# A change to a kernel

A Trainium2 kernel in raw Bass. Each change is traced through the code before it is run; then its result is given, and at the end why.

## The inputs

From the reference program:

~~~python
kernel_name = 'mk_adj_resnorm_d2_adj_r2_0b3b0b'
_drawn_inputs = setup_inputs
def setup_inputs(seed: int=0):
    np.random.seed(seed)
    _w = jnp.asarray
    def _rec_inputs():
        import jax
        import jax.numpy as jnp
        _gk = jax.random.key(seed)
        x = -0.0005207 + 1.001 * jax.random.normal(jax.random.fold_in(_gk, 1), (4096, 128), jnp.float32)
        _w = (1.0 + jnp.arange(4096, dtype=jnp.float32)) ** (-0.5)
        _w = _w / _w.mean()
        _pij = jnp.clip(0.000976562 * _w[:, None] * _w[None, :], 0.0, 1.0)
        _a = jax.random.uniform(jax.random.fold_in(_gk, 2), (4096, 4096)) < _pij
        _a = jnp.logical_or(_a, jnp.eye(4096, dtype=bool))
        _af = _a.astype(jnp.float32)
        _af = _af * jax.random.uniform(jax.random.fold_in(_gk, 3), (4096, 4096), jnp.float32, 0.05, 1)
        adj = _af
        return (x, adj)
    x, adj = _rec_inputs()
    def _L0_gnn_setup():
        import jax, jax.numpy as jnp
        import numpy as np
        N, F_IN, F_OUT = (4096, 128, 128)
        key = jax.random.key(seed)
        k1, k2, k3, k4 = jax.random.split(key, 4)
        X = jax.random.normal(k1, (N, F_IN), dtype=jnp.float32)
        A = jax.random.uniform(k2, (N, N), dtype=jnp.float32)
        W = jax.random.normal(k3, (F_OUT, F_IN), dtype=jnp.float32) * (1.0 / np.sqrt(F_IN))
        b = jax.random.normal(k4, (F_OUT,), dtype=jnp.float32) * 0.01
        return {'X': X, 'A': A, 'W': W, 'b': b}
    _L0_gnn_all = _L0_gnn_setup()
    _L0_gnn_in = {k: v for k, v in _L0_gnn_all.items() if k in ('W', 'b')}
    del _L0_gnn_all
    def _L1_gnn_setup():
        import jax, jax.numpy as jnp
        import numpy as np
        N = 4096
        F_IN = 128
        F_OUT = 128
        key = jax.random.key(seed)
        k_x, k_adj, k_kernel, k_bias, k_beta = jax.random.split(key, 5)
        x = jax.random.normal(k_x, (N, F_IN), dtype=jnp.float32)
        adj = jax.random.uniform(k_adj, (N, N), dtype=jnp.float32)
        limit = float(np.sqrt(6.0 / (F_IN + F_OUT)))
        kernel = jax.random.uniform(k_kernel, (F_IN, F_OUT), dtype=jnp.float32, minval=-limit, maxval=limit)
        bias = 0.01 * jax.random.normal(k_bias, (F_OUT,), dtype=jnp.float32)
        beta = 0.01 * jax.random.normal(k_beta, (N,), dtype=jnp.float32)
        return {'x': x, 'adj': adj, 'kernel': kernel, 'bias': bias, 'beta': beta}
    _L1_gnn_all = _L1_gnn_setup()
    _L1_gnn_in = {k: v for k, v in _L1_gnn_all.items() if k in ('kernel', 'bias', 'beta')}
    del _L1_gnn_all
    return {'x': x, 'adj': adj, 'L0_gnn_W': _L0_gnn_in['W'], 'L0_gnn_b': _L0_gnn_in['b'], 'L1_gnn_kernel': _L1_gnn_in['kernel'], 'L1_gnn_bias': _L1_gnn_in['bias'], 'L1_gnn_beta': _L1_gnn_in['beta']}
def setup_inputs(seed=0):
    import zlib
    import numpy as np
    out = dict(_drawn_inputs(seed))
    spreads = {}
    factors = {'L0_gnn_b': 5.583, 'L1_gnn_bias': 7.002, 'L1_gnn_beta': 8.0}
    for name, (base, spread) in spreads.items():
        noise = np.random.default_rng([zlib.crc32(name.encode()), seed]).standard_normal(out[name].shape)
        drawn = base * np.exp(spread * noise) if base else spread * noise
        out[name] = jnp.asarray(drawn.astype(out[name].dtype))
    for name, factor in factors.items():
        out[name] = (out[name] * factor).astype(out[name].dtype)
    return out
~~~

## The kernel

This version passes the check below.

~~~python
from contextlib import ExitStack
import concourse.bass as bass
from concourse import mybir
N = 4096
F = 128
P = 128
NP = 8
B = N // NP
T = B // P
HALF = T // 2 * B
SLOTS = 12
STAGING_SLOTS = 4
RESULT_SLOTS = 3
KEEP = 4
AHEAD = 3
NATIVE = [0, 1, 2, 3, 4, 7]
NHI, NLO = 4, 4
EPS = 1e-5
TINY = 1.2e-38
LAST = NP - 1
FINAL = [I for I in range(LAST) if LAST - I <= KEEP] + [I for I in range(LAST) if LAST - I > KEEP]
STORES = 2
class Use:
    def __init__(self, J, I):
        self.J, self.I, self.native = J, I, J in NATIVE
class Load:
    def __init__(self, J, I, degree_pos):
        self.J, self.I, self.degree_pos = J, I, degree_pos
        self.waits = {}
def layer0_uses():
    stages = []
    for t in range(LAST):
        first = list(range(min(2, t - 1))) if t > 1 else []
        late = [t - 2, t - 1] if t == LAST - 1 else []
        rest = [J for J in range(t) if J not in first + late]
        stages.append([Use(J, t) for J in first] + [Use(t - 1, I) for I in range(t - 1, -1, -1)] + [Use(J, t) for J in rest])
    t = LAST
    stages.append([Use(J, t - 1) for J in late] + [Use(t - 1, I) for I in range(t - 1, -1, -1)])
    behind = [Use(J, t) for J in (5, 6, 0, 1)]
    final = [Use(t, I) for I in FINAL]
    closing = [Use(J, t) for J in (2, 3, 4, 7)]
    return stages, behind, final, closing
def layer0_loads():
    stages = []
    for t in range(NP):
        loads = [Load(J, t, J) for J in range(t)]
        again = [Load(t - 1, I, None) for I in range(t - 1, -1, -1) if t - 1 - I > KEEP]
        loads = loads[:2] + again + loads[2:]
        loads += [Load(J, t, J) for J in range(t, NP)]
        stages.append(loads)
    again = [Load(LAST, I, None) for I in FINAL if LAST - I > KEEP]
    return stages, again
def degree_count(t, pos):
    return (NP - 1) * t + max(pos, 1)
def place_blocks():
    stages, behind, final, closing = layer0_uses()
    load_stages, again = layer0_loads()
    uses = [u for stage in stages for u in stage] + behind + final + closing
    loads = [l for st in load_stages for l in st] + again
    native = split = 0
    for n, u in enumerate(uses):
        u.position = n
        if u.native:
            u.index, native = native, native + 1
        else:
            u.index, split = split, split + 1
    reuse = [Use(J, LAST) for J in range(NP)]
    for J, u in enumerate(reuse):
        u.native, u.index, u.position = False, split + J, len(uses) + J
    next_panel = [Load(J, LAST - 1, None) for J in range(NP)]
    position_of = {(u.J, u.I): u.position for u in uses + reuse}
    staging_from = next(u.position for u in uses if not u.native) - AHEAD
    results_from = final[0].position
    until = {}
    for n in range(SLOTS + STAGING_SLOTS + RESULT_SLOTS):
        until[n] = len(uses) + NP + 1 if n < SLOTS else staging_from if n < SLOTS + STAGING_SLOTS else results_from
    free = [(s, {}) for s in sorted(until, reverse=True)]
    held, dropped, queue = {}, [], uses + reuse
    taken = {n: 0 for n in until}
    position = 0
    staging_waits = {"native": 0, "degrees": 0}
    for n, l in enumerate(loads + next_panel):
        drops = l.degree_pos is not None and l.J - l.I > KEEP
        last_use = next((u.position for u in stages[l.I + 1]), 0) if drops else position_of[(l.J, l.I)]
        if n >= len(loads):
            last_use = len(uses) + NP
        while True:
            fits = [f for f in free if last_use < until[f[0]]]
            if fits:
                break
            if dropped and dropped[0].degree_pos >= 1:
                d = dropped.pop(0)
                free.append((d.slot, {"degrees": degree_count(d.I, d.degree_pos)}))
                continue
            u = queue[position]
            b = held[(u.J, u.I)]
            u.load = b
            position += 1
            if u.I == LAST and u in uses:
                continue
            waits = {"native": u.index + 1} if u.native else {"split": 2 * u.index + 2}
            if b.degree_pos is not None:
                waits["degrees"] = degree_count(b.I, b.degree_pos)
            free.append((b.slot, waits))
            del held[(u.J, u.I)]
        free.remove(fits[0])
        l.slot, l.waits = fits[0]
        l.number, l.position = n, position
        taken[l.slot] += 1
        l.arrived = 16 * taken[l.slot]
        if SLOTS <= l.slot < SLOTS + STAGING_SLOTS and l.degree_pos is not None:
            staging_waits["degrees"] = max(staging_waits["degrees"], degree_count(l.I, l.degree_pos))
        if drops:
            dropped.append(l)
        else:
            held[(l.J, l.I)] = l
    for u in queue[position:]:
        u.load = held[(u.J, u.I)]
    staging_waits["native"] = sum(u.native for u in uses[:staging_from])
    return stages, behind, final, closing, load_stages, again, reuse, next_panel, split, staging_waits
def two_gnn_layers(nc, x, adj, w0t, b0, w1, b1, beta, out):
    f32, f32r = mybir.dt.float32, mybir.dt.float32r
    ALU, ACT = mybir.AluOpType, mybir.ActivationFunctionType
    stages, behind, final, closing, load_stages, again, reuse, next_panel, splits0, staging_waits = place_blocks()
    ring = [l.slot for l in next_panel]
    arrived1 = [l.arrived for l in next_panel]
    ctx = ExitStack()
    with ctx:
        def sb(name, shape, dt=f32):
            return ctx.enter_context(nc.sbuf_tensor(name, shape, dt))
        def sem(name):
            return ctx.enter_context(nc.semaphore(name))
        blocks = sb("blocks", [P, SLOTS, T * B])
        feat = sb("feat", [P, NP, T * F])
        split_y = [J for J in range(NP) if J not in NATIVE]
        hi_y, lo_y = (sb(n, [P, len(split_y), T * F], f32r) for n in ("hi_y", "lo_y"))
        with nc.sbuf_tensor("result_slots", [P, RESULT_SLOTS, T * B], f32) as result_slots:
            pass
        hi_x, lo_x = (sb(n, [P, len(NATIVE), T * F], f32r) for n in ("hi_x", "lo_x"))
        scaled = sb("scaled", [P, len(NATIVE), T * F])
        with nc.sbuf_tensor("staging_slots", [P, STAGING_SLOTS, T * B], f32) as staging_slots:
            pass
        hi_a = sb("hi_a", [P, NHI, HALF], f32r)
        lo_a = sb("lo_a", [P, NLO, HALF], f32r)
        work = sb("work", [P, T * B])
        part = work[:, :]
        z = work[:, 0:2 * B].rearrange("p (s c) -> p s c", s=2)
        agg = work[:, 2 * B:4 * B].rearrange("p (s c) -> p s c", s=2)
        w0_sb, w1_sb = sb("w0_sb", [F, F]), sb("w1_sb", [F, F])
        b0_sb, b1_sb = sb("b0_sb", [P, T * F]), sb("b1_sb", [P, T * F])
        ident, ident_r = sb("ident", [P, P]), sb("ident_r", [P, P], f32r)
        self_f = sb("self_f", [P, T * F])
        biased = sb("biased", [P, T * F])
        ones = sb("ones", [P, 1])
        neg_half = sb("neg_half", [P, T])
        beta_sb, rowsum = sb("beta_sb", [P, NP * T]), sb("rowsum", [P, NP * T])
        dinv = sb("dinv", [P, NP * T])
        scale = sb("scale", [P, NP * T])
        positive, clamped, power = sb("positive", [P, T]), sb("clamped", [P, T]), sb("power", [P, T])
        scale4, beta4 = sb("scale4", [P, T]), sb("beta4", [P, T])
        stats, meanvar = sb("stats", [P, T, 6]), sb("meanvar", [P, T, 2])
        eps, zeros = sb("eps", [P, T]), sb("zeros", [P, T])
        vareps, rstd = sb("vareps", [P, T]), sb("rstd", [P, T])
        negmean, shift = sb("negmean", [P, T]), sb("shift", [P, T])
        bank = [ctx.enter_context(nc.psum_tensor(f"bank{i}", [P, B], f32)) for i in range(NP)]
        block_in = [sem(f"block_in{s}") for s in range(SLOTS + STAGING_SLOTS + RESULT_SLOTS)]
        x_in = [sem(f"x_in{t}") for t in range(NP)]
        consts_in = sem("consts_in")
        ident_zero, consts_set, ident_done, ident_r_done = (sem(n) for n in ("ident_zero", "consts_set", "ident_done", "ident_r_done"))
        degrees = sem("degrees")
        folded = sem("folded")
        rowsum_ready = sem("rowsum_ready")
        rowsum_saved = sem("rowsum_saved")
        pool_step, vec_step, act_step = sem("pool_step"), sem("vec_step"), sem("act_step")
        dinv_ready = sem("dinv_ready")
        y_ready = sem("y_ready")
        hi_ready, lo_ready = sem("hi_ready"), sem("lo_ready")
        half_used = sem("half_used")
        native_used = sem("native_used")
        agg_ready = sem("agg_ready")
        proj_ready, proj_read = sem("proj_ready"), sem("proj_read")
        var_ready, rstd_ready = sem("var_ready"), sem("rstd_ready")
        normed = sem("normed")
        hi_x_ready = sem("hi_x_ready")
        x1_ready = sem("x1_ready")
        self_ready = sem("self_ready")
        biased_ready = sem("biased_ready")
        scale_set = sem("scale_set")
        stored = [sem(f"stored{i}") for i in range(STORES)]
        x_v = x.rearrange("(b p k) f -> b p (k f)", b=NP, p=P)
        out_v = out.rearrange("(b p k) f -> b p (k f)", b=NP, p=P)
        adj_flat = adj.rearrange("i j p c -> (i j p c)")
        x1_order = FINAL + [LAST]
        def slot_of(n):
            if n < SLOTS:
                return blocks[:, n, :]
            n -= SLOTS
            return staging_slots[:, n, :] if n < STAGING_SLOTS else result_slots[:, n - STAGING_SLOTS, :]
        def hi(J):
            return hi_x[:, NATIVE.index(J), :] if J in NATIVE else hi_y[:, split_y.index(J), :]
        def lo(J):
            return lo_x[:, NATIVE.index(J), :] if J in NATIVE else lo_y[:, split_y.index(J), :]
        def split_of(s, J):
            return splits0 + NP * s + J
        def columns(s):
            if isinstance(s, int):
                return slice(s * T, (s + 1) * T)
            return bass.ds(s * T, T)
        def arrival(s, J):
            if isinstance(s, int) and s == 0:
                return reuse[J].load.slot, reuse[J].load.arrived
            return ring[J], arrived1[J] + (s - 1) * 16
        block = ctx.enter_context(nc.Block())
        @block.sync
        def _(sync):
            def load(l):
                if "degrees" in l.waits:
                    sync.wait_ge(degrees, l.waits["degrees"])
                if "native" in l.waits:
                    sync.wait_ge(native_used, l.waits["native"])
                if "split" in l.waits:
                    sync.wait_ge(lo_ready, l.waits["split"])
                sync.dma_start(slot_of(l.slot), adj[LAST - l.I, LAST - l.J, :, :]).then_inc(block_in[l.slot], 16)
            for t in range(NP):
                for n, l in enumerate(load_stages[t]):
                    load(l)
                    if n == NP - 3:
                        sync.dma_start(feat[:, LAST - t, :], x_v[LAST - t, :, :]).then_inc(x_in[t], 16)
            for l in again + next_panel:
                load(l)
            with sync.Fori(0, NP // 2 - 1) as r:
                for u in range(2):
                    s = 2 * r + (2 + u)
                    for J in range(NP):
                        start = sync.snap((s * NP + (LAST - J)) * (P * T * B))
                        source = adj_flat[bass.ds(start, P * T * B)].rearrange("(p c) -> p c", p=P)
                        sync.wait_ge(lo_ready, 2 * split_of(s - 1, J) + 2)
                        sync.dma_start(blocks[:, ring[J], :], source).then_inc(block_in[ring[J]], 16)
        @block.gpsimd
        def _(pool):
            nc.gpsimd.memset(ident[:, :], 0.0).then_inc(ident_zero, 1)
            nc.gpsimd.memset(ones[:, :], 1.0).then_inc(consts_set, 1)
            nc.gpsimd.memset(neg_half[:, :], -0.5).then_inc(consts_set, 1)
            nc.gpsimd.memset(eps[:, :], EPS).then_inc(consts_set, 1)
            nc.gpsimd.memset(zeros[:, :], 0.0).then_inc(consts_set, 1)
            pool.wait_ge(ident_zero, 1)
            nc.gpsimd.affine_select(out=ident[:, :], in_=ident[:, :], compare_op=ALU.not_equal, fill=1.0,
                                    base=0, pattern=[[-1, P]], channel_multiplier=1).then_inc(ident_done, 1)
            pool.wait_ge(consts_set, 4)
            for t in range(NP):
                pool.wait_ge(rowsum_saved, t + 1)
                cols = columns(LAST - t)
                nc.gpsimd.tensor_scalar(clamped[:, :], rowsum[:, cols], 1.0, TINY, ALU.add, ALU.max).then_inc(pool_step, 1)
                nc.gpsimd.tensor_scalar(positive[:, :], rowsum[:, cols], 1.0, 0.0, ALU.add, ALU.is_gt).then_inc(pool_step, 1)
                pool.wait_ge(pool_step, 3 * t + 2)
                nc.gpsimd.tensor_tensor(power[:, :], clamped[:, :], neg_half[:, :], ALU.pow).then_inc(pool_step, 1)
                pool.wait_ge(pool_step, 3 * t + 3)
                nc.gpsimd.tensor_tensor(dinv[:, cols], power[:, :], positive[:, :], ALU.mult).then_inc(dinv_ready, 1)
            def deviation(e):
                steps = 3 * NP + 3 * e
                pool.wait_ge(var_ready, e + 1)
                nc.gpsimd.tensor_tensor(vareps[:, :], meanvar[:, :, 1], eps[:, :], ALU.add).then_inc(pool_step, 1)
                nc.gpsimd.tensor_tensor(negmean[:, :], zeros[:, :], meanvar[:, :, 0], ALU.subtract).then_inc(pool_step, 1)
                if not isinstance(e, int) or e >= 1:
                    pool.wait_ge(normed, e)
                pool.wait_ge(pool_step, steps + 2)
                nc.gpsimd.tensor_tensor(rstd[:, :], vareps[:, :], neg_half[:, :], ALU.pow).then_inc(pool_step, 1)
                pool.wait_ge(pool_step, steps + 3)
                nc.gpsimd.tensor_tensor(shift[:, :], negmean[:, :], rstd[:, :], ALU.mult).then_inc(rstd_ready, 1)
            deviation(0)
            with pool.Fori(1, NP) as e:
                deviation(e)
            with pool.Fori(0, NP) as s:
                pool.wait_ge(x1_ready, NP)
                pool.wait_ge(proj_read, s + NP)
                nc.gpsimd.tensor_tensor(biased[:, :], feat[:, s, :], b1_sb[:, :], ALU.add).then_inc(biased_ready, 1)
                deviation(s + NP)
        @block.scalar
        def _(act):
            for dst, src in ((w0_sb, w0t), (w1_sb, w1), (b0_sb, b0), (b1_sb, b1), (beta_sb, beta)):
                act.dma_start(dst[:, :], src).then_inc(consts_in, 16)
            act.wait_ge(ident_done, 1)
            nc.scalar.activation(ident_r[:, :], ident[:, :], ACT.Copy).then_inc(ident_r_done, 1)
            def hi_half(q, h, slot, count):
                if h == 0:
                    act.wait_ge(block_in[slot], count)
                if not isinstance(q, int) or 2 * q + h >= NHI:
                    act.wait_ge(half_used, 2 * q + h - (NHI - 1))
                buf = (2 * hi_half.static + h) % NHI
                nc.scalar.activation(hi_a[:, buf, :], slot_of(slot)[:, h * HALF:(h + 1) * HALF], ACT.Copy).then_inc(hi_ready, 1)
            def hi_use(u, halves=(0, 1)):
                hi_half.static = u.index
                for h in halves:
                    hi_half(u.index, h, u.load.slot, u.load.arrived)
            def copy_out(e, bank_of, buf):
                if not isinstance(e, int) or e >= 2:
                    act.wait_ge(proj_ready, e - 1)
                else:
                    act.wait_ge(dinv_ready, NP)
                nc.scalar.activation(agg[:, buf, :], bank_of[:, :], ACT.Copy).then_inc(agg_ready, 1)
            act.wait_ge(native_used, staging_waits["native"])
            act.wait_ge(degrees, staging_waits["degrees"])
            for u in [u for stage in stages for u in stage] + behind:
                if not u.native:
                    hi_use(u)
            def normalise(e, dst, buf):
                act.wait_ge(rstd_ready, e + 1)
                for k in range(T):
                    last = nc.scalar.activation(dst[:, k * F:(k + 1) * F], z[:, buf, k * F:(k + 1) * F], ACT.Identity,
                                                bias=shift[:, k:k + 1], scale=rstd[:, k:k + 1])
                last.then_inc(normed, 1)
            def normalise0(e):
                I = x1_order[e]
                normalise(e, feat[:, LAST - I, :], e % 2)
                act.wait_ge(normed, e + 1)
                nc.scalar.activation(hi(I), feat[:, LAST - I, :], ACT.Copy).then_inc(hi_x_ready, 1)
            for n, u in enumerate(final):
                act.wait_ge(native_used, u.index + 1)
                copy_out(n, bank[u.I], n % 2)
                if n >= 1:
                    normalise0(n - 1)
            normalise0(NP - 2)
            def layer1_step(s, parity, first=False):
                for J in range(NP):
                    slot, count = arrival(s, J)
                    q = split_of(s, J)
                    hi_half.static = splits0 + J
                    hi_half(q, 0, slot, count)
                    if J == 1:
                        if first:
                            act.wait_ge(native_used, closing[-1].index + 1)
                        else:
                            act.wait_ge(half_used, 2 * split_of(s, 0))
                        copy_out(s + NP - 1, bank[LAST] if first else bank[1 - parity], 1 - parity)
                    hi_half(q, 1, slot, count)
                    if J == 4:
                        normalise0(LAST) if first else normalise(s - 1 + NP, z[:, 1 - parity, :], 1 - parity)
                    if J == 5:
                        nc.scalar.activation(beta4[:, :], beta_sb[:, columns(s)], ACT.Copy).then_inc(act_step, 1)
                        act.wait_ge(act_step, s + 1)
                        for k in range(T):
                            last = nc.scalar.activation(self_f[:, k * F:(k + 1) * F], feat[:, s, k * F:(k + 1) * F],
                                                        ACT.Copy, scale=beta4[:, k:k + 1])
                        last.then_inc(self_ready, 1)
                    if J == 6 and not first and not (isinstance(s, int) and s == 0):
                        store(s - 1, 1 - parity)
            def store(s, buf):
                act.wait_ge(normed, s + NP + 1)
                act.dma_start(out_v[s, :, :], z[:, buf, :]).then_inc(stored[buf], 16)
            act.wait_ge(consts_in, 80)
            layer1_step(0, 0, first=True)
            layer1_step(1, 1)
            with act.Fori(0, NP // 2 - 1) as r:
                layer1_step(2 * r + 2, 0)
                layer1_step(2 * r + 3, 1)
            act.wait_ge(half_used, 2 * split_of(NP, 0))
            copy_out(2 * NP - 1, bank[1], 1)
            normalise(2 * NP - 1, z[:, 1, :], 1)
            store(LAST, 1)
            act.wait_ge(stored[0], 16 * (NP // 2))
            act.wait_ge(stored[1], 16 * (NP // 2))
        @block.vector
        def _(vec):
            steps = [0, 0]
            def link(instruction):
                instruction.then_inc(vec_step, 1)
                steps[0] += 1
                vec.wait_ge(vec_step, steps[0] + steps[1])
            def degree(l):
                if l.degree_pos == 0:
                    return
                vec.wait_ge(block_in[l.slot], l.arrived)
                if l.degree_pos == 1:
                    other = load_stages[l.I][0]
                    vec.wait_ge(block_in[other.slot], other.arrived)
                    first = slot_of(other.slot)
                else:
                    vec.wait_ge(degrees, degree_count(l.I, l.degree_pos) - 1)
                    first = part
                nc.vector.tensor_tensor(part, first, slot_of(l.slot), ALU.add).then_inc(degrees, 1)
            def lo_half(q, h, slot, static):
                vec.wait_ge(hi_ready, 2 * q + h + 1)
                if not isinstance(q, int) or 2 * q + h >= NLO:
                    vec.wait_ge(half_used, 2 * q + h - (NLO - 1))
                hi_part = hi_a[:, (2 * static + h) % NHI, :].bitcast(f32)
                nc.vector.tensor_tensor(lo_a[:, (2 * static + h) % NLO, :], slot_of(slot)[:, h * HALF:(h + 1) * HALF],
                                        hi_part, ALU.subtract).then_inc(lo_ready, 1)
            def lo_use(u):
                for h in range(2):
                    lo_half(u.index, h, u.load.slot, u.index)
            def fold(t):
                vec.wait_ge(degrees, degree_count(t, NP - 1))
                link(nc.vector.tensor_tensor(part[:, 0:2 * B], part[:, 0:2 * B], part[:, 2 * B:4 * B], ALU.add))
                nc.vector.tensor_tensor(part[:, 0:B], part[:, 0:B], part[:, B:2 * B], ALU.add).then_inc(folded, 1)
            def save_rowsum(t):
                vec.wait_ge(rowsum_ready, t + 1)
                nc.vector.tensor_copy(rowsum[:, columns(LAST - t)], bank[LAST][:, 0:T]).then_inc(rowsum_saved, 1)
            def scale_features(t):
                vec.wait_ge(x_in[t], 16)
                vec.wait_ge(dinv_ready, t + 1)
                y = scaled[:, NATIVE.index(t), :] if t in NATIVE else part[:, 0:T * F]
                for k in range(T):
                    last = nc.vector.tensor_scalar(y[:, k * F:(k + 1) * F], feat[:, LAST - t, k * F:(k + 1) * F],
                                                   dinv[:, columns(LAST - t)][:, k:k + 1], None, ALU.mult)
                if t in NATIVE:
                    last.then_inc(y_ready, 1)
                else:
                    link(last)
                    link(nc.vector.tensor_copy(hi(t), y))
                    nc.vector.tensor_tensor(lo(t), y, hi(t).bitcast(f32), ALU.subtract).then_inc(y_ready, 1)
                if t == 0:
                    vec.wait_ge(consts_in, 80)
                vec.wait_ge(y_ready, t + 1)
                link(nc.vector.tensor_tensor(feat[:, LAST - t, :], feat[:, LAST - t, :], b0_sb[:, :], ALU.add))
            def residual(e, proj_bank, features, factor, buf, next_scale=None):
                if not isinstance(e, int) or e >= 1:
                    vec.wait_ge(rstd_ready, e)
                if not isinstance(e, int) or e >= 2:
                    vec.wait_ge(normed, e - 1)
                vec.wait_ge(proj_ready, e + 1)
                for k in range(T):
                    last = nc.vector.scalar_tensor_tensor(z[:, buf, k * F:(k + 1) * F], proj_bank[:, k * F:(k + 1) * F],
                                                          factor[:, k:k + 1], features[:, k * F:(k + 1) * F],
                                                          ALU.mult, ALU.add)
                last.then_inc(proj_read, 1)
                vec.wait_ge(proj_read, e + 1)
                for k in range(T):
                    last = nc.vector.bn_stats(stats[:, k, :], z[:, buf, k * F:(k + 1) * F])
                link(last)
                if next_scale is not None:
                    nc.vector.tensor_copy(scale4[:, :], scale[:, columns(next_scale)]).then_inc(scale_set, 1)
                for k in range(T):
                    last = nc.vector.bn_aggr(meanvar[:, k, :], stats[:, k, :])
                last.then_inc(var_ready, 1)
            def residual0(e):
                I = x1_order[e]
                residual(e, bank[I], feat[:, LAST - I, :], dinv[:, columns(LAST - I)], e % 2)
            def split0(e):
                I = x1_order[e]
                vec.wait_ge(hi_x_ready, e + 1)
                nc.vector.tensor_tensor(lo(I), feat[:, LAST - I, :], hi(I).bitcast(f32), ALU.subtract).then_inc(x1_ready, 1)
            vec.wait_ge(consts_set, 1)
            early = []
            for t in range(NP):
                pending = [u for u in stages[t] if not u.native and u not in early]
                for l in load_stages[t]:
                    while pending and pending[0].position < l.position:
                        lo_use(pending.pop(0))
                    if l.degree_pos is not None:
                        degree(l)
                        if pending and pending[0].load.number <= l.number:
                            lo_use(pending.pop(0))
                fold(t)
                for u in pending:
                    lo_use(u)
                following = behind if t == LAST else [u for u in stages[t + 1] if u.J < t]
                early = [u for u in following if not u.native and u.J < t]
                if t == LAST:
                    lo_use(early[0])
                save_rowsum(t)
                for u in early[t == LAST:]:
                    lo_use(u)
                scale_features(t)
            link(nc.vector.tensor_tensor(scale[:, :], rowsum[:, :], beta_sb[:, :], ALU.add))
            link(nc.vector.reciprocal(scale[:, :], scale[:, :]))
            nc.vector.tensor_copy(scale4[:, :], scale[:, columns(0)]).then_inc(scale_set, 1)
            for n in range(NP - 1):
                residual0(n)
                if n >= 1:
                    split0(n - 1)
            split0(NP - 2)
            def layer1_step(s, parity, first=False):
                for J in range(NP):
                    slot = arrival(s, J)[0]
                    for h in range(2):
                        lo_half(split_of(s, J), h, slot, splits0 + J)
                    if J == 2:
                        residual0(LAST) if first else residual1(s - 1, 1 - parity)
                    if J == 5 and first:
                        split0(LAST)
            def residual1(s, buf):
                vec.wait_ge(scale_set, s + 1)
                if not isinstance(s, int) or s >= STORES:
                    vec.wait_ge(stored[buf], store_count(s, buf))
                vec.wait_ge(biased_ready, s + 1)
                residual(s + NP, bank[2 + buf], biased[:, :], scale4, buf,
                         None if isinstance(s, int) and s == LAST else s + 1)
            def store_count(s, buf):
                return (s - buf) * 8
            layer1_step(0, 0, first=True)
            layer1_step(1, 1)
            before = steps[0]
            with vec.Fori(0, NP // 2 - 1) as r:
                steps[1] = r * 2
                layer1_step(2 * r + 2, 0)
                layer1_step(2 * r + 3, 1)
            assert steps[0] - before == 2
            steps[0], steps[1] = before + 2 * (NP // 2 - 1), 0
            residual1(LAST, 1)
        @block.tensor
        def _(pe):
            opened = set()
            def opens(b):
                if b in opened:
                    return False
                opened.add(b)
                return True
            def block_native(u, stop):
                pe.wait_ge(y_ready, u.J + 1)
                pe.wait_ge(block_in[u.load.slot], u.load.arrived)
                for k in range(T):
                    last = nc.tensor.matmul(bank[u.I][:, :], scaled[:, NATIVE.index(u.J), k * F:(k + 1) * F],
                                            slot_of(u.load.slot)[:, k * B:(k + 1) * B], start=opens(u.I),
                                            stop=stop and k == T - 1)
                last.then_inc(native_used, 1)
            def block_split(J, q, static, dst, start, stop):
                for h in range(2):
                    pe.wait_ge(lo_ready, 2 * q + h + 1)
                    for k in range(T // 2):
                        tile = (h * (T // 2) + k) * F
                        hf, lf = hi(J)[:, tile:tile + F], lo(J)[:, tile:tile + F]
                        ha = hi_a[:, (2 * static + h) % NHI, k * B:(k + 1) * B]
                        la = lo_a[:, (2 * static + h) % NLO, k * B:(k + 1) * B]
                        done = stop and h == 1 and k == T // 2 - 1
                        nc.tensor.matmul(dst[:, :], hf, ha, start=start and h == 0 and k == 0, stop=False)
                        nc.tensor.matmul(dst[:, :], hf, la, start=False, stop=False)
                        last = nc.tensor.matmul(dst[:, :], lf, ha, start=False, stop=done)
                    last.then_inc(half_used, 1)
            def add_self(t):
                pe.wait_ge(ident_r_done, 1)
                for k in range(T):
                    cols = bank[t][:, k * P:(k + 1) * P]
                    if t in NATIVE:
                        nc.tensor.matmul(cols, scaled[:, NATIVE.index(t), k * F:(k + 1) * F], ident[:, :], start=False, stop=False)
                    else:
                        for f in (hi(t), lo(t)):
                            nc.tensor.matmul(cols, f[:, k * F:(k + 1) * F], ident_r[:, :], start=False, stop=False)
            def layer0_block(u, stop=False):
                pe.wait_ge(y_ready, u.J + 1)
                if u.native:
                    block_native(u, stop)
                else:
                    block_split(u.J, u.index, u.index, bank[u.I], opens(u.I), stop)
                if u.J == u.I and not stop:
                    add_self(u.I)
            def sum_degrees(t):
                pe.wait_ge(folded, t + 1)
                if t >= 1:
                    pe.wait_ge(rowsum_saved, t)
                for g in range(T):
                    last = nc.tensor.matmul(bank[LAST][:, g:g + 1], part[:, g * P:(g + 1) * P], ones[:, :],
                                            start=True, stop=True)
                last.then_inc(rowsum_ready, 1)
            def project(e, dst, weights, buf):
                pe.wait_ge(agg_ready, e + 1)
                for k in range(T):
                    last = nc.tensor.matmul(dst[:, k * F:(k + 1) * F], agg[:, buf, k * P:(k + 1) * P],
                                            weights[:, :], start=True, stop=True)
                last.then_inc(proj_ready, 1)
            def project0(e):
                project(e, bank[x1_order[e]], w0_sb, e % 2)
            pe.wait_ge(consts_set, 1)
            pe.wait_ge(consts_in, 80)
            for t, stage in enumerate(stages):
                for u in stage:
                    layer0_block(u)
                sum_degrees(t)
            pe.wait_ge(rowsum_saved, NP)
            for u in behind:
                layer0_block(u)
            for n, u in enumerate(final):
                layer0_block(u, stop=True)
                if n >= 1:
                    project0(n - 1)
            for n, u in enumerate(closing):
                if u.J == LAST:
                    add_self(LAST)
                layer0_block(u, stop=u.J == LAST)
                if n == 0:
                    project0(NP - 2)
            def layer1_step(s, parity, first=False):
                acc = bank[parity]
                for J in range(NP):
                    if first:
                        pe.wait_ge(x1_ready, x1_order.index(J) + 1)
                    if J == LAST:
                        pe.wait_ge(self_ready, s + 1)
                        for k in range(T):
                            nc.tensor.matmul(acc[:, k * P:(k + 1) * P], self_f[:, k * F:(k + 1) * F], ident[:, :],
                                             start=False, stop=False)
                    block_split(J, split_of(s, J), splits0 + J, acc, J == 0, J == LAST)
                    if J == 1:
                        if first:
                            project0(LAST)
                        else:
                            if not isinstance(s, int) or s >= 3:
                                pe.wait_ge(proj_read, s + NP - 2)
                            project(s + NP - 1, bank[3 - parity], w1_sb, 1 - parity)
            pe.wait_ge(proj_read, NP - 1)
            layer1_step(0, 0, first=True)
            layer1_step(1, 1)
            with pe.Fori(0, NP // 2 - 1) as r:
                layer1_step(2 * r + 2, 0)
                layer1_step(2 * r + 3, 1)
            project(2 * NP - 1, bank[3], w1_sb, 1)
def kernel(x, adj, L0_gnn_W, L0_gnn_b, L1_gnn_kernel, L1_gnn_bias, L1_gnn_beta):
    import numpy as np
    import concourse.bacc as bacc
    from concourse.bass_utils import run_bass_kernel_spmd
    a = np.asarray(adj).reshape(NP, P, T, NP, P, T)
    arrays = {
        "x_in": np.ascontiguousarray(x),
        "adj_in": np.ascontiguousarray(a.transpose(0, 3, 4, 5, 2, 1)).reshape(NP, NP, P, T * B),
        "w0t_in": np.ascontiguousarray(np.asarray(L0_gnn_W).T),
        "b0_in": np.ascontiguousarray(np.tile(np.asarray(L0_gnn_b), (P, T))),
        "w1_in": np.ascontiguousarray(L1_gnn_kernel),
        "b1_in": np.ascontiguousarray(np.tile(np.asarray(L1_gnn_bias), (P, T))),
        "beta_in": np.ascontiguousarray(np.asarray(L1_gnn_beta).reshape(NP, P, T).transpose(1, 0, 2)).reshape(P, NP * T),
    }
    nc = bacc.Bacc("TRN2", target_bir_lowering=False, num_devices=1)
    f32 = mybir.dt.float32
    aps = [nc.dram_tensor(k, v.shape, f32, kind="ExternalInput").ap() for k, v in arrays.items()]
    out = nc.dram_tensor("out", (N, F), f32, kind="ExternalOutput").ap()
    two_gnn_layers(nc, *aps, out)
    r = run_bass_kernel_spmd(nc, [arrays], core_ids=[0])
    return r.results[0]["out"]
~~~

## The check

Each version is built for the chip and then run in the instruction-level simulator with its race detector on. The run must end, and the outputs must be finite and agree with the reference within bounds. A version can fail by a data race, a semaphore race, a deadlock, NaN or inf, wrong values, a read of memory that it has not written, or a refusal by the build. The simulator fills memory that was never written with NaN and refuses most reads of bytes that still belong to an earlier tile. The race detector takes semaphore waits and drains, with what follows from them, as order. Queue order serves between TensorE's matmuls and transposes, except in the row-tile case below; on another engine it does not order a compute instruction's write after an earlier compute instruction's read, whatever the distance. It also counts as data races, when nothing orders them, two engines on one PSUM bank and 32-partition quadrant, reads included; two matmuls from different row tiles of one tiling mode into one bank and quadrant; and two Pool instructions in which different Q7 cores both read or both write the same 16 partitions, the cores being counted from each operand's start partition. A wait on an engine's compute instruction covers its earlier compute instructions. Most reads of SBUF or PSUM bytes last written under another tensor's name are refused, padding included.

## Change 1, to the kernel above

~~~diff
--- before.py
+++ after.py
@@ -8,12 +8,12 @@
 B = N // NP
 T = B // P
 HALF = T // 2 * B
-SLOTS = 12
+SLOTS = 11
 STAGING_SLOTS = 4
-RESULT_SLOTS = 3
+RESULT_SLOTS = 4
 KEEP = 4
 AHEAD = 3
-NATIVE = [0, 1, 2, 3, 4, 7]
+NATIVE = list(range(8))
 NHI, NLO = 4, 4
 EPS = 1e-5
 TINY = 1.2e-38
@@ -69,7 +69,7 @@
         u.native, u.index, u.position = False, split + J, len(uses) + J
     next_panel = [Load(J, LAST - 1, None) for J in range(NP)]
     position_of = {(u.J, u.I): u.position for u in uses + reuse}
-    staging_from = next(u.position for u in uses if not u.native) - AHEAD
+    staging_from = next(u.position for u in uses + reuse if not u.native) - AHEAD
     results_from = final[0].position
     until = {}
     for n in range(SLOTS + STAGING_SLOTS + RESULT_SLOTS):
@@ -133,7 +133,6 @@
         blocks = sb("blocks", [P, SLOTS, T * B])
         feat = sb("feat", [P, NP, T * F])
         split_y = [J for J in range(NP) if J not in NATIVE]
-        hi_y, lo_y = (sb(n, [P, len(split_y), T * F], f32r) for n in ("hi_y", "lo_y"))
         with nc.sbuf_tensor("result_slots", [P, RESULT_SLOTS, T * B], f32) as result_slots:
             pass
         hi_x, lo_x = (sb(n, [P, len(NATIVE), T * F], f32r) for n in ("hi_x", "lo_x"))
@@ -455,7 +454,7 @@
                     lo_use(u)
                 following = behind if t == LAST else [u for u in stages[t + 1] if u.J < t]
                 early = [u for u in following if not u.native and u.J < t]
-                if t == LAST:
+                if t == LAST and early:
                     lo_use(early[0])
                 save_rowsum(t)
                 for u in early[t == LAST:]:
~~~

### Trace

1. Hunks in order.
   - Constants: `SLOTS` 12→11 (`blocks`, `block_in`), `RESULT_SLOTS` 3→4, and `NATIVE` becomes all eight J, which resizes `hi_x`, `lo_x` and `scaled`.
   - `staging_from` now searches `uses + reuse`. It feeds `until` and `staging_waits`.
   - The allocation of `hi_y`/`lo_y` goes.
   - The vector loop guards `lo_use(early[0])` with `and early`.

2. Space, per partition, with T*B = 4*512 floats = 8 KiB:
   - `blocks` goes 96→88 KiB.
   - `hi_y`/`lo_y` lose 8 KiB.
   - `hi_x`+`lo_x` go 24→32 KiB.
   - `scaled` goes 12→16 KiB.
   - The net is 4 KiB less.
   - The overlay `result_slots` is 4*8 = 32 KiB, equal to `hi_x`+`lo_x`. `staging_slots` is 32 KiB, equal to `hi_a`+`lo_a`. The space closes.

3. Does anything still evaluate `hi_y`? `hi(J)` reads `hi_x[...] if J in NATIVE else hi_y[...]`. Every J is in `NATIVE`, so the second arm never runs. In `scale_features`, the `link(nc.vector.tensor_copy(hi(t), y))` branch is likewise skipped. No name error.

4. Is the unguarded `early[0]` the only list hazard? For t == 7, `early` keeps only non-native uses of `behind`, so it is now empty, and the guard skips it. `early[True:]` is an empty slice. Closed.

5. Are native operands valid for J = 5, 6? `scaled[:, NATIVE.index(5), :]` is index 5, written by `scale_features(5)`, which then increments `y_ready`. PE waits `y_ready >= u.J + 1`. The operands are fp32 in SBUF and the output is fp32 in a bank, with 512 columns. Legal.

6. Counting uses. The stages, `behind` (4), `final` (7) and `closing` (4) cover each (J, I) pair once, 64 in all. So `behind` ends at position 52, `final` is 53..59 and `closing` is 60..63. All 64 are native, so `split` = 0 and the reuse positions start at 64.

7. `staging_from = next(u.position for u in uses + reuse if not u.native) - AHEAD`. No entry of `uses` is non-native, so the first hit is reuse at 64, and `staging_from` = 61. Then `staging_waits["native"] = sum(u.native for u in uses[:staging_from])` = 61. Previously the first split use lay in the early stages, so the value was much smaller.

8. Where is 61 awaited? ACT runs, before its use loop:
   `act.wait_ge(native_used, staging_waits["native"])`.
   The following loop over stages and `behind` does nothing now, since no use is split. After it comes `for n, u in enumerate(final)`, with `copy_out(n, bank[u.I], n % 2)`, which increments `agg_ready`. So no `agg_ready` increment can be issued before `native_used` reaches 61.

9. Can PE reach 61 without `agg_ready`? By the code:
   - Stages and `behind` give 53 increments.
   - `final[0]`: `native_used` = 54, no project since n = 0.
   - `final[1]`: `native_used` = 55, then `project0(0)` runs `pe.wait_ge(agg_ready, 1)`.
   - The remaining finals and `closing[0]`, which would bring 56..61, sit behind that wait in PE's program.
   TensorE pulls only weight loads ahead; the Trainium skill (TensorE page) states that matmuls start and complete in program order. PE stops at 55.

10. Could another engine raise either semaphore? `native_used` is raised only in `block_native` on PE. `agg_ready` is raised only in `copy_out` on ACT. ACT awaits 61 with the value at 55; PE awaits `agg_ready` 1 with the value at 0. A closed cycle, independent of timing.

11. Does an earlier stop intervene? The pool's `dinv_ready` needs row sums. PE gives those in the stages, where `sum_degrees(t)` needs `folded` from the vector engine; neither depends on ACT's held wait. ACT's `ident_r` copy and its constant loads precede the wait. The loads of sync wait on `native_used` values of uses already popped. Loads for `next_panel` can wait on late values, but these come after all layer 0 loads. The allocator could in principle meet a missing `held` entry with 11 `blocks` slots. Panel 7 takes 8 of them, but the longer-lived staging slots (limit 61) can take the loads for the final blocks (53..59), so that suspicion is not established.

12. The result overlay: `hi_x` is first written by `normalise0(0)`, after `native_used` covers position 53, while those slots serve only uses below 53. Sound, though never reached.

13. Weighing: space, names, operands and the result overlay hold. The staging wait moved to 61, ahead of the ACT copies that PE needs at 55. That cycle is met on every schedule, before any output is written. The forecast is a deadlock between ACT and PE, with a small residue for a build-time placement failure.

Verdict before the run: it deadlocks (chance of passing: 3 in 100).

### Result

The version deadlocked.

~~~text
DeadlockException: Deadlock detected!
simulate(): machine quiescent with 37 timeline(s) still parked — deadlock:
  core 0 I-1456: parked on SemWait { wait: SyncWait { sync_type: semaphore, id: 146, ant_name: Some("proj_ready"), wait_mode: sem_ge_imm, wait_value: Some(1), wait_reg: None }, receive_overhead_ns: 7 }
  core 0 I-232: parked on SemWait { wait: SyncWait { sync_type: semaphore, id: 144, ant_name: Some("native_used"), wait_mode: sem_ge_imm, wait_value: Some(56), wait_reg: None }, receive_overhead_ns: 0 }
  core 0 I-2578: parked on SemWait { wait: SyncWait { sync_type: semaphore, id: 145, ant_name: Some("agg_ready"), wait_mode: sem_ge_imm, wait_value: Some(1), wait_reg: None }, receive_overhead_ns: 29 }
[cut]
~~~

## Trying a fix

Step 10 names the cycle: agg_ready 1 is PE's wait in project0(0), proj_ready 1 the vector engine's in residual0(0). native_used 56 is likely a sync load; ACT's 61 falls in the cut part. The wait must guard hi_a's first write, now in layer 1.

~~~diff
--- before.py
+++ after.py
@@ -298,6 +298,4 @@
                     act.wait_ge(dinv_ready, NP)
                 nc.scalar.activation(agg[:, buf, :], bank_of[:, :], ACT.Copy).then_inc(agg_ready, 1)
-            act.wait_ge(native_used, staging_waits["native"])
-            act.wait_ge(degrees, staging_waits["degrees"])
             for u in [u for stage in stages for u in stage] + behind:
                 if not u.native:
@@ -320,4 +318,6 @@
                     normalise0(n - 1)
             normalise0(NP - 2)
+            act.wait_ge(native_used, staging_waits["native"])
+            act.wait_ge(degrees, staging_waits["degrees"])
             def layer1_step(s, parity, first=False):
                 for J in range(NP):
~~~

ACT can now issue all seven copies. normalise0(NP - 2) needs project0(6), which PE issues after closing[0], the 61st native use, so the moved wait is reachable. It still precedes the first hi_a write, and lo_a follows through hi_ready. The remaining risk is a later fault in layer 1, with splits0 = 0 or 11 block slots, which this deadlock hid; the counts found there are consistent. Chance of passing: 89 in 100.

The patched version passed the check.

The pass confirms that the early wait closed the cycle. The patch cures it, keeps the whole change and adds no order: `normalise0(NP - 2)` already follows `closing[0]`, the 61st use. What it gives up is cover for split uses in layer 0, whose `hi_use` would now precede the wait. Just before `layer1_step(0, 0, first=True)` would serve too. The 56 is a sync load's: only sync and ACT wait on `native_used`, and ACT was held at its wait for 61. The patched version was not run on a chip.

## Why change 1 failed

What decides the case is program order on two engines with waits that cannot be met, which the code shows. In the kernel before the change the first split use is at position 32, so the same wait asks for 29, which the stages meet. The Trainium skill's page on debugging hangs lists unsatisfiable semaphore waits as a cause, so a chip would hang too (not run).

The trace in hindsight. The forecast was right, and steps 7 to 9 decided it. Recounted, the stages give 2+4+6+8+10+10+9 = 49 and `behind` makes 53; `final[2]` to `final[6]` with `closing[0]` would bring 56 to 61.

Step 7 has one false phrase: "the first split use lay in the early stages". It lies in stage 6, at position 32, giving a wait of 29.

The doubt in step 11 about a failed placement is settled: the program was built and ran to the deadlock. The write of `hi_x` in step 12 was not reached in that run, but the patched version reached it and passed. No second fault was hidden behind the first.

To carry over. When a change turns every block to one kind, recompute each threshold derived from the first block of the other kind. Then check that the engine waiting for it does not itself supply, behind that wait, what the counting engine needs before that count.
